# Reordering of the aggregate-reciprocal, denominator-reciprocal and final-division work between the Pool and Vector streams in the overlapped attention steps

A Trainium2 kernel in raw Bass, reviewed for correctness before it was run.

## The reference

~~~python
import numpy as np
import jax
import jax.numpy as jnp
def _softmax(x, axis=-1):
    return jax.nn.softmax(x, axis=axis)
def _gelu(x):
    return jax.nn.gelu(x, approximate=True)
def _silu(x):
    return jax.nn.silu(x)
def _sigmoid(x):
    return jax.nn.sigmoid(x)
def _layernorm(x, axis=-1, eps=1e-05):
    m = jnp.mean(x, axis=axis, keepdims=True)
    v = jnp.var(x, axis=axis, keepdims=True)
    return (x - m) / jnp.sqrt(v + eps)
def _scatter_add(tgt, idx, src, axis=0):
    return tgt.at[idx].add(src)
def _segment_sum(src, seg, n):
    return jax.ops.segment_sum(src, seg, n)
kernel_name = 'mk_macaron_d1_jaxref_r8_beb9ea'
def setup_inputs(seed: int=0):
    np.random.seed(seed)
    _w = jnp.asarray
    def _L0_attn_setup():
        import jax, jax.numpy as jnp
        import numpy as np
        D_MODEL = 128
        N_HEAD = 16
        HEAD_DIM = D_MODEL // N_HEAD
        EPS = 1e-06
        B, T = (4, 128)
        def _eml(x, agg, eps=EPS):
            return jnp.log(jnp.abs(x) + eps) - jnp.log(agg + eps)
        def _split_heads(t):
            b, s, _ = t.shape
            return t.reshape(b, s, N_HEAD, HEAD_DIM).transpose(0, 2, 1, 3)
        key = jax.random.key(seed)
        k0, k1, k2, k3 = jax.random.split(key, 4)
        x = jax.random.normal(k0, (B, T, D_MODEL), dtype=jnp.float32)
        bound = 0.1 / np.sqrt(D_MODEL)
        w_qkv = jax.random.uniform(k1, (3 * D_MODEL, D_MODEL), jnp.float32, -bound, bound)
        w_ky = jax.random.uniform(k2, (D_MODEL, D_MODEL), jnp.float32, -bound, bound)
        w_proj = jax.random.uniform(k3, (D_MODEL, D_MODEL), jnp.float32, -bound, bound)
        return {'x': x, 'w_qkv': w_qkv, 'w_ky': w_ky, 'w_proj': w_proj}
    _L0_attn_in = _L0_attn_setup()
    def _L0_ffn_setup():
        import jax, jax.numpy as jnp
        import numpy as np
        S, N, D, F, E = (256, 8, 128, 512, 8)
        STD = 0.02
        key = jax.random.key(seed)
        ks = jax.random.split(key, 5)
        x = jax.random.normal(ks[0], (S, N, D), dtype=jnp.float32)
        Wg = jax.random.normal(ks[1], (E, D), dtype=jnp.float32) * STD
        W1 = jax.random.normal(ks[2], (E, F, D), dtype=jnp.float32) * STD
        b1 = jnp.zeros((E, F), dtype=jnp.float32)
        W2 = jax.random.normal(ks[3], (E, D, F), dtype=jnp.float32) * STD
        b2 = jnp.zeros((E, D), dtype=jnp.float32)
        return {'x': x, 'Wg': Wg, 'W1': W1, 'b1': b1, 'W2': W2, 'b2': b2}
    _L0_ffn_in = _L0_ffn_setup()
    _d = {'L0_attn_x': _L0_attn_in['x'], 'L0_attn_w_qkv': _L0_attn_in['w_qkv'], 'L0_attn_w_ky': _L0_attn_in['w_ky'], 'L0_attn_w_proj': _L0_attn_in['w_proj'], 'L0_ffn_Wg': _L0_ffn_in['Wg'], 'L0_ffn_W1': _L0_ffn_in['W1'], 'L0_ffn_b1': _L0_ffn_in['b1'], 'L0_ffn_W2': _L0_ffn_in['W2'], 'L0_ffn_b2': _L0_ffn_in['b2']}
    _x0 = _d['L0_attn_x']
    _d['L0_attn_x'] = jax.random.normal(jax.random.fold_in(jax.random.key(seed), 1), (4, 512, 128), dtype=_x0.dtype)
    del _x0
    return _d
def reference(L0_attn_x, L0_attn_w_qkv, L0_attn_w_ky, L0_attn_w_proj, L0_ffn_Wg, L0_ffn_W1, L0_ffn_b1, L0_ffn_W2, L0_ffn_b2):
    def _L0_attn_ref(x, w_qkv, w_ky, w_proj):
        import jax, jax.numpy as jnp
        import numpy as np
        D_MODEL = 128
        N_HEAD = 16
        HEAD_DIM = D_MODEL // N_HEAD
        EPS = 1e-06
        B, T = (4, 128)
        def _eml(x, agg, eps=EPS):
            return jnp.log(jnp.abs(x) + eps) - jnp.log(agg + eps)
        def _split_heads(t):
            b, s, _ = t.shape
            return t.reshape(b, s, N_HEAD, HEAD_DIM).transpose(0, 2, 1, 3)
        b, t, _ = x.shape
        qkv = x @ w_qkv.T
        q, k, v = jnp.split(qkv, 3, axis=-1)
        q, k, v = (_split_heads(q), _split_heads(k), _split_heads(v))
        scale = 1.0 / np.sqrt(HEAD_DIM)
        L = jnp.einsum('bhqd,bhkd->bhqk', q, k) * scale
        mask = jnp.tril(jnp.ones((t, t), dtype=L.dtype))[None, None]
        k_y = _split_heads(x @ w_ky.T)
        L_y = jnp.einsum('bhqd,bhkd->bhqk', q, k_y) * scale
        agg = jnp.sum(jnp.exp(jnp.clip(L_y, -15.0, 15.0)) * mask, axis=-1, keepdims=True) + EPS
        r = _eml(L, agg)
        w = jax.nn.softplus(r) * mask
        A = w / (jnp.sum(w, axis=-1, keepdims=True) + EPS)
        out = jnp.einsum('bhqk,bhkd->bhqd', A, v)
        out = out.transpose(0, 2, 1, 3).reshape(b, t, D_MODEL)
        return out @ w_proj.T
    def _L0_ffn_ref(x, Wg, W1, b1, W2, b2):
        import jax, jax.numpy as jnp
        import numpy as np
        S, N, D, F, E = (256, 8, 128, 512, 8)
        STD = 0.02
        scores = jnp.einsum('snd,ed->sne', x, Wg)
        prob = jax.nn.softmax(scores, axis=-1)
        top1_idx = jnp.argmax(prob, axis=-1)
        top1_prob = jnp.take_along_axis(prob, top1_idx[..., None], axis=-1)[..., 0]
        y = jnp.zeros_like(x)
        n_experts = Wg.shape[0]
        for e in range(n_experts):
            h = jax.nn.gelu(jnp.einsum('snd,fd->snf', x, W1[e]) + b1[e], approximate=False)
            ye = jnp.einsum('snf,df->snd', h, W2[e]) + b2[e]
            mask = (top1_idx == e)[..., None]
            y = y + jnp.where(mask, ye * top1_prob[..., None], 0.0)
        return y
    x = L0_attn_x
    x = x + 0.5 * _L0_ffn_ref(_layernorm(x, axis=-1), L0_ffn_Wg, L0_ffn_W1, L0_ffn_b1, L0_ffn_W2, L0_ffn_b2)
    x = x + _L0_attn_ref(_layernorm(x, axis=-1), L0_attn_w_qkv, L0_attn_w_ky, L0_attn_w_proj)
    x = x + 0.5 * _L0_ffn_ref(_layernorm(x, axis=-1), L0_ffn_Wg, L0_ffn_W1, L0_ffn_b1, L0_ffn_W2, L0_ffn_b2)
    return x
_drawn_inputs = setup_inputs
def setup_inputs(seed=0):
    import zlib
    import numpy as np
    out = dict(_drawn_inputs(seed))
    spreads = {'L0_ffn_b1': (0.0, 0.8), 'L0_ffn_b2': (0.0, 0.457)}
    factors = {'L0_attn_w_qkv': 8.0,
     'L0_attn_w_ky': 8.0,
     'L0_attn_w_proj': 8.0,
     'L0_ffn_Wg': 2.965,
     'L0_ffn_W1': 5.925,
     'L0_ffn_W2': 5.367}
    for name, (base, spread) in spreads.items():
        noise = np.random.default_rng([zlib.crc32(name.encode()), seed]).standard_normal(out[name].shape)
        drawn = base * np.exp(spread * noise) if base else spread * noise
        out[name] = jnp.asarray(drawn.astype(out[name].dtype))
    for name, factor in factors.items():
        out[name] = (out[name] * factor).astype(out[name].dtype)
    return out
~~~

## The kernel before

This version passed the check below.

Parts that the change does not touch are left out, as marked.

~~~python
import numpy as np
import concourse.bass as bass
from concourse import mybir
from contextlib import ExitStack
P = 128
NT = 16
NB, TB = 4, 4
SEQ = TB * P
E, F = 8, 512
FC = F // P
W1_W = F + FC
RING = 4
FETCHED, FASTER = 4, 7
NS = NT + E - 1
H, HD = 16, 8
HP = H // 2
TERMS = 3
Q_TERMS = (0, 0, 1, 1, 0, 2, 1, 2)
K_TERMS = (0, 1, 0, 1, 2, 0, 2, 1)
PRODUCTS = len(Q_TERMS)
KROWS = HD * PRODUCTS
SQRT, EXP_AND_LN, GELU = 3, 6, 10
EPS = 1e-6
LN_EPS = 1e-5
SCALE = float(1.0 / np.sqrt(HD))
CLIP = 15.0 / SCALE
MASKED = -3.0e4
EXP_MOST, EXP_LEAST = float(np.exp(15.0)), float(np.exp(-15.0))
STEPS = NB * HP
LAG = HP + 4
SEG_J = ((0,), (3, 1), (2,))
SEG_N = (512, 512, 256)
SEG_MASK = (128, 0, 128)
Y_TILES = (((3, 0),), ((2, 0), (0, 384)), ((1, 0),))
Y_N = (512, 512, 256)
Y_MASK = (0, 128, 256)
Y_EXPS = (2, 6, 8)
DIRECT = (1, 2)
QUERY_PARTS = 4
QUAD = 32
PJ_BANK = 4
SLOTS = (slice(0, 2), slice(2, 4), slice(4, 6))
TWO_SLOTS = LAG
AV_BANK = 6
QV_BANK = 6
WEIGH_TILES = (0, 1, 3, 2)
AO_COL = 256
J_OFF = {0: 0, 3: 512, 1: 640, 2: 1024}
HEAD_W = 1280
STACK_DMAS = 16 * PRODUCTS
A_AT = HP - 1
R_AT = A_AT + 1
Q_AT = R_AT + 1
C_AT = LAG + HP - 1
V_AT = C_AT + 1
N_AT = LAG + HP + 1
T_AT = N_AT + 1
P_AT = T_AT + 1
X_AT = P_AT + 1
END_STEP = (NB - 1) * HP + X_AT + 2
LN_PARTS = ((0, 0, 2), (0, 2, 4), (1, 0, 1), (1, 1, 4), (2, 0, 3), (2, 3, 4))
PROJECTIONS = ((0, 0), (1, 0), (2, 0), (0, 1), (1, 1), (2, 1), (0, 2), (0, 3), (1, 2), (1, 3), (2, 2), (2, 3))
STACKS = ((0, 1), (1, 2), (2, 3), (3, 4), (4, 5), (5, 6), (6, 8), (8, 10), (10, 12))
FIRST_PROJECTIONS = 3
FIRST_ROWS = 2
LN_EARLY = (NB - 1) * HP + N_AT
TURN_AT = ((NB - 1) * HP + Q_AT + 8, (NB - 1) * HP + Q_AT + 9, STEPS + LAG - 1, (NB - 1) * HP + X_AT)
MIDDLE = (1, 2)
ROUTE_TILES = ((0, 8), (8, 16)), ((0, 8), (8, 16))
SCORE_BANKS, RANK_BANKS, INDEX_BANK, COEF_BANK = ((2, 3), (3, 2)), ((4, 5), (5, 4)), 2, 3
ROW_PARTS = ((0, 6), (6, 12), (12, 16))
TURN_BANK = ((0, 1, 0, 1), (0, 1, 0, 7), (7, 7, 0, 1))
# ... lines 73 to 82 left out
FILLS = [(kind, s - (LAG if kind else 0), g) for s in range(STEPS + LAG) for g in range(3)
# ... lines 84 to 88 left out
def dve_reads(n):
    return sum(not (by_act if kind else direct)(s, g) for kind, s, g in FILLS[:n + 1])
def exps_before(s):
    return 8 * min(s, LAG) + 2 * max(s - LAG, 0)
# ... lines 93 to 102 left out
HEADS_IN = {ao_fill(v + 3): v + 2 for v in range(0, STEPS, 2) if ao_shared(v)}
def build(nc, x_in, wattn_in, wg_in, w1_in, w2_in, b2_in, out):
    f32, bf16, u32, i32 = mybir.dt.float32, mybir.dt.bfloat16, mybir.dt.uint32, mybir.dt.int32
    ALU, ACT, AX = mybir.AluOpType, mybir.ActivationFunctionType, mybir.AxisListType.X
    ds = bass.ds
    ctx = ExitStack()
    with ctx:
        def sb(name, shape, dt=f32):
            return ctx.enter_context(nc.sbuf_tensor(name, shape, dt))
        def sem(name):
            return ctx.enter_context(nc.semaphore(name))
        X = sb("X", [P, NT, P])
# ... lines 115 to 119 left out
        REM = R1[:, 4096:5120].rearrange("p (r n) -> p r n", r=2)
        WB = R1[:, 0:5120].rearrange("p (r n) -> p r n", r=2)
        QP3 = R1[:, 5120:5888].bitcast(bf16).rearrange("p (t n) -> p t n", t=TERMS)
        AOT = R1[:, 5888:6400]
        AO = R1[:, 6400:6976].rearrange("p (i h c) -> p i h c", i=TB, h=H)
        NUM = R1[:, 6976:7488].rearrange("p (i h c) -> p i h c", i=TB, h=H)
        OT = R1[:, 7488:8000]
        QREM = OT
# ... lines 128 to 132 left out
        VS = R2[:, HEAD_W:1536].rearrange("p (k h c) -> p k h c", k=2, h=H)
# ... lines 134 to 136 left out
        QS, YS, KS = stacks[:, 0], stacks[:, 1], stacks[:, 2]
        XSF = R3[:, 0:NT * 2 * P]
        XS = XSF.rearrange("p (t d) -> p t d", t=NT)
        XT = R3[:, 18048:18048 + NT * P]
        TC = R3[:, 20992:20992 + NT * TERMS * NS // 2].bitcast(bf16)\
# ... lines 142 to 144 left out
        RH = R3[:, 22528:23552].bitcast(bf16).rearrange("p (n r) -> p n r", n=NT)
        TH = R3[:, 23552:23552 + NT * NT // 2].bitcast(bf16).rearrange("p (n t) -> p n t", n=NT)
        TI = R3[:, 23680:23680 + NT * NT].bitcast(bf16).rearrange("p (n k t) -> p n k t", n=NT, k=2)
        SH = R3[:, 23936:23936 + NT * NS // 2].bitcast(bf16).rearrange("p (n s) -> p n s", n=NT)
        HT = R3[:, 8960:9984].rearrange("p (r n) -> p r n", r=2)
# ... lines 150 to 156 left out
        mapm = T3[:, 704:704 + NS * E].rearrange("p (s e) -> p s e", s=NS)
        rt = sb("rt", [P, 6, TB * H])
        mx, cmin, ssum, posf = (T3[:, 896 + 16 * k:912 + 16 * k] for k in range(4))
        bst = T3[:, 960:968]
# ... lines 161 to 166 left out
        QT = sb("QT", [P, NT, P])
        VF = sb("V", [P, NT * H * (HD + 1) + QUAD])
        V = VF[:, 0:NT * H * (HD + 1)].rearrange("p (n h c) -> p n h c", n=NT, h=H)
        QPS = sb("QPS", [P, 2, HP, SEQ], bf16)
        QB = QPS[:, 0, :, :].rearrange("p q n -> p (q n)")[:, 0:TERMS * 2 * SEQ]\
            .rearrange("p (t n) -> p t n", t=TERMS)
        LATE = R1[:, 5888:7424].bitcast(bf16).rearrange("p (t n) -> p t n", t=TERMS)
        SP3 = (LATE, R2B[:, 0], R2B[:, 2], QB, LATE, R2B[:, 0])
        CL3 = sb("CL3", [P, 2, SEQ])
        CL = [CL3] + [R2[:, 1536 + a:1536 + a + 2 * n].rearrange("p (r n) -> p r n", r=2)
                      for a, n in ((0, 4 * P), (8 * P, 2 * P))]
        WA = sb("WA", [P, 5, P])
        WH = sb("WH", [P, 2, P])
        WG = sb("WG", [P, E])
        WC = sb("WC", [P, E])
# ... lines 182 to 185 left out
        MA = sb("MA", [P, SEQ + P])
        MB = sb("MB", [P, 5 * P], i32)
# ... lines 188 to 204 left out
        PS = ctx.enter_context(nc.psum_tensor("PS", [P, 8, 512], f32))
        rows_d = nc.dram_tensor("rows_d", (NT * P, 2 * P), f32, kind="Internal").ap()
        x_d = nc.dram_tensor("x_d", (NT * P, P), f32, kind="Internal").ap()
# ... lines 208 to 288 left out
        s_pool = sem("pool_chain")
        s_apre = sem("agg_sums_ready")
        s_arec = sem("agg_reciprocals_ready")
        s_dpre = sem("last_denominator_part_ready")
        s_den = sem("denominators_summed")
# ... lines 294 to 304 left out
        WCOL = (0, 2, 3)
# ... lines 306 to 416 left out
        def _(pool):
# ... lines 418 to 536 left out
            def third_term(m):
                pool.wait_ge(s_mid, m + 1)
                pool.tensor_tensor(term_of(m, 2), REM[:, m % 2, :], term_of(m, 1), ALU.subtract).then_inc(s_lo, 1)
            def agg_sums(b):
                pool.wait_ge(s_e, exps_before((b + 1) * HP))
                if b:
                    pool.wait_ge(s_asum, directs_before((b + 1) * HP))
                a = agg[:, :, :, b * HP:(b + 1) * HP].rearrange("p i par s -> p (i par) s")
                by_pair = [rt[:, k, :].rearrange("p (i s) -> p i s", s=HP) for k in range(2)]
                link(pool.tensor_scalar(by_pair[0], a, 2.0, 5 * EPS, ALU.mult, ALU.add))
                pool.tensor_scalar(by_pair[1], a, 3 * EPS, None, ALU.add).then_inc(s_apre, 1)
            def scale_q(b):
                t4 = rt[:, 1, :]
                pool.wait_ge(s_arec, b + 1)
                link(pool.tensor_scalar(t4, t4, SCALE, None, ALU.mult))
                for i in range(TB):
                    q = QT[:, b * TB + i, :].rearrange("p (par d pair) -> p par d pair", par=2, d=HD)
                    r = spread(t4[:, i * H:(i + 1) * H].rearrange(
                        "p (par o pair) -> p par o pair", par=2, o=1), 2, HD)
                    pool.tensor_tensor(q, q, r, ALU.mult).then_inc(s_qsc, 1)
            def query_part(b, part):
                t0, t4, s_, u_, p_, den = (rt[:, j, :] for j in range(6))
                if part == 0:
                    link(pool.tensor_scalar(s_, t0, EPS, None, ALU.mult))
                    link(pool.tensor_tensor(u_, s_, s_, ALU.mult))
                    link(pool.tensor_scalar(p_, u_, 1.0 / 9.0, 1.0 / 7.0, ALU.mult, ALU.add))
                    return
                link(pool.tensor_tensor(p_, p_, u_, ALU.mult))
                link(pool.tensor_scalar(p_, p_, (1.0 / 5.0, 1.0 / 3.0, 1.0)[part - 1], None, ALU.add))
                if part == 3:
                    link(pool.tensor_tensor(p_, p_, s_, ALU.mult))
                    pool.tensor_scalar(ckf(b), p_, 2.0, None, ALU.mult).then_inc(s_ck, 1)
            def value_sums(b):
                if b == 0:
                    for i in (2, 3, 8):
                        pool.wait_ge(s_stk[i], STACK_DMAS)
                    pool.wait_ge(s_vc, NT)
                else:
                    pool.wait_ge(s_cv, b)
                of = [V[:, b * TB + i, :, 0:HD] for i in range(3)]
                pool.tensor_tensor(VS[:, 0], of[0], of[1], ALU.add).then_inc(s_vs1, 1)
                pool.wait_ge(s_vs1, b + 1)
                pool.tensor_tensor(VS[:, 1], VS[:, 0], of[2], ALU.add).then_inc(s_vs, 1)
            def key_counts(b):
                pool.wait_ge(s_ck, b + 1)
                if b:
                    pool.wait_ge(s_num, b)
                den = rt[:, 5, :]
                seen_h = spread(seen[:, :].rearrange("p (n o) -> p n o", o=1), 2, H)
                link(pool.tensor_tensor(den.rearrange("p (i h) -> p i h", i=TB), ck[:, b % 2, :, :],
                                        seen_h, ALU.mult))
                if b == NB - 1:
                    pool.tensor_scalar(den, den, EPS, None, ALU.add).then_inc(s_dpre, 1)
                else:
                    link(pool.tensor_scalar(den, den, EPS, None, ALU.add))
            def scaled_q_terms(b):
                pool.wait_ge(s_qrem, b + 1)
                if b:
                    pool.wait_ge(s_qps, STACK_DMAS * b)
                pool.tensor_copy(QP3[:, 1, :], QREM).then_inc(s_qmid, 1)
                pool.wait_ge(s_qmid, b + 1)
                pool.tensor_tensor(QP3[:, 2, :], QREM, QP3[:, 1, :], ALU.subtract).then_inc(s_qlo, 1)
            def normalise(b):
                aof = AO.rearrange("p i h c -> p (i h) c")
                numf = NUM.rearrange("p i h c -> p (i h) c")
                pool.wait_ge(s_vp, b + 1)
                pool.wait_ge(s_ao, HP * (b + 1))
                if b == NB - 1:
                    pool.tensor_tensor(numf, numf, aof[:, :, 0:HD], ALU.add).then_inc(s_sum, 1)
                    return
                den = rt[:, 5, :]
                pool.tensor_tensor(den, den, aof[:, :, HD], ALU.add).then_inc(s_den, 1)
                link(pool.tensor_tensor(numf, numf, aof[:, :, 0:HD], ALU.add))
                pool.wait_ge(s_drec, b + 1)
                pool.tensor_tensor(numf, numf, spread(den.rearrange("p (n o) -> p n o", o=1), 2, HD),
                                   ALU.mult).then_inc(s_num, 1)
            def clip_and_mask(s, g):
                n = directs_before(s) + g
                pool.wait_ge(s_exq, n)
                link(pool.tensor_scalar(CL[g][:, :, :], CL[g][:, :, :], EXP_MOST, EXP_LEAST, ALU.min, ALU.max))
                if g == 1:
                    diagonal = CL[1][:, :, 2 * P:4 * P].rearrange("p r (j k) -> p r j k", j=2)
                    pattern = [[0, 2], [0, 2], [-1, P]]
                else:
                    diagonal = CL[2][:, :, P:2 * P]
                    pattern = [[0, 2], [-1, P]]
                pool.affine_select(out=diagonal, in_=diagonal, compare_op=ALU.is_ge, fill=0.0, base=0,
                                   pattern=pattern, channel_multiplier=1).then_inc(s_clip, 1)
            def lower_triangle(v):
                pool.wait_ge(s_ln, 2 * v + 2)
                diagonal = weights(v)[:, :, J_OFF[2]:J_OFF[2] + P]
                pool.affine_select(out=diagonal, in_=diagonal, compare_op=ALU.is_ge, fill=0.0, base=0,
                                   pattern=[[0, 2], [1, P]], channel_multiplier=-1).then_inc(s_low, 1)
            def terms(s):
                m = s - 1 + FIRST_PROJECTIONS
                if s == 1:
                    second_term(2)
                    third_term(2)
                if 0 < s < A_AT:
                    second_term(m)
                    third_term(m)
                elif s == A_AT:
                    second_term(m)
                elif s == R_AT:
                    third_term(m - 1)
                    second_term(m)
                elif s == Q_AT:
                    third_term(m - 1)
                    second_term(m)
                    third_term(m)
            for s in range(END_STEP):
                if 0 < s - LAG <= STEPS - LAG:
                    lower_triangle(s - LAG - 1)
                for b in range(NB):
                    at = s - b * HP
                    if at == (R_AT if b else A_AT):
                        agg_sums(b)
                    if at == R_AT and not LAG <= s < STEPS:
                        scale_q(b)
                    if at == Q_AT + (b in MIDDLE):
                        scaled_q_terms(b)
                    if at == (C_AT - 4 if b else C_AT - 5):
                        value_sums(b)
                    if at == V_AT:
                        key_counts(b)
                    if at == N_AT and s >= STEPS:
                        normalise(b)
                terms(s)
                for b in range(NB):
                    at = s - b * HP
                    if b in MIDDLE:
                        if at in (Q_AT + 2, Q_AT + 3, Q_AT + 4, Q_AT + 6):
                            query_part(b, min(at - Q_AT - 2, QUERY_PARTS - 1))
                    elif at == Q_AT:
                        for part in range(QUERY_PARTS):
                            query_part(b, part)
                if LAG <= s < STEPS:
                    for g in DIRECT:
                        clip_and_mask(s, g)
                    for b in range(NB):
                        at = s - b * HP
                        if at == R_AT:
                            scale_q(b)
                        if at == N_AT:
                            normalise(b)
            last_inverse(1, (NB - 1) * TB)
            pool.wait_ge(s_pa, TB * STEPS)
            scaled_differences(1)
            slot_experts(1)
            gather(1)
            scatter_back(1)
        @block.scalar
        def _(act):
            def tables(number):
                act.add_instruction(mybir.InstLoadActFuncSet(
                    name=nc.get_next_instruction_name(), act_func_set_id=number,
                    engine=mybir.EngineType.Activation, ins=[], outs=[]))
            def deviations(part):
                _, b0, b1 = LN_PARTS[part]
                act.wait_ge(s_var, part + 1)
                act.activation(lnt[:, 1, b0 * TB:b1 * TB], lnt[:, 0, b0 * TB:b1 * TB], ACT.Sqrt)\
                    .then_inc(s_std, 1)
            def copy_xnt(k, b0, b1, xnt):
                for g in range(b0, b1):
                    act.wait_ge(s_tp, NB * k + g + 1)
                    act.activation(xnt[:, g * SEQ:(g + 1) * SEQ], PS[:, TURN_BANK[k][g], :], ACT.Copy)\
                        .then_inc(s_xnt, 1)
            def normal_rows(n0, n1, norms):
                act.wait_ge(s_nb, norms)
                for n in range(n0, n1):
                    act.activation(XN1[:, n, :], X[:, n, :], ACT.Identity, bias=shift[:, n:n + 1],
                                   scale=lnt[:, 2, n:n + 1]).then_inc(s_xn, 1)
            def gelu(r, s, k):
                act.wait_ge(s_up, s + (r * NS + 1))
                for c in range(FC):
                    if c == 0 and (not isinstance(s, int) or s >= 2):
                        act.wait_ge(s_dn, s + (r * NS - 1))
                    last = act.activation(HT[:, k % 2, c * P:(c + 1) * P],
                                          PS[:, k % 2, c * P:(c + 1) * P], ACT.Gelu,
                                          bias=W1[:, k, F + c:F + c + 1])
                last.then_inc(s_h, 1)
            def ffn(r):
                act.wait_ge(s_shr, r + 1)
                act.activation(ex, ex, ACT.Exp).then_inc(s_ex, 1)
                act.wait_ge(s_th, r + 1)
                act.activation(TI[:, :, 0, :], TH, ACT.Identity, scale=number[:, 0:1]).then_inc(s_tin, 1)
                act.wait_ge(s_pos, r + 1)
                for k in range(RING):
                    e = act.value_load(emap[0:1, k:k + 1], min_val=0, max_val=E - 1)
                    act.dma_start(W1[:, k, :], w1_in[ds(e, 1), :, :].rearrange("o p n -> p (o n)"))\
                        .then_inc(s_w1[k], 16)
                tables(GELU)
                for k in range(RING):
                    gelu(r, k, k)
                with act.Fori(1, NS // RING) as g:
                    for k in range(RING):
                        gelu(r, g * RING + k, k)
                for s in range(NS // RING * RING, NS):
                    gelu(r, s, s % RING)
            tables(SQRT)
            copy_xnt(0, 0, 2, XNT1)
            deviations(0)
            act.dma_start(W2, w2_in).then_inc(s_w2, 16)
            copy_xnt(0, 2, 4, XNT1)
            normal_rows(0, 2, 1)
            deviations(1)
            normal_rows(2, 8, 1)
            normal_rows(8, 16, 2)
            tables(EXP_AND_LN)
            ffn(0)
            def first_term(m):
                u, c = m // 2, m % 2
                act.wait_ge(s_pj, m + 1)
# ... lines 750 to 785 left out
            def after(s):
# ... lines 787 to 794 left out
                if FIRST_ROWS <= s < NT // 2:
                    q_rows(s)
                if not LAG <= s < STEPS - 1:
                    late(s)
            def late(s):
# ... lines 800 to 845 left out
            for s in range(END_STEP):
                v = s - LAG
                if LAG <= s < STEPS:
                    for b in MIDDLE:
                        if s - b * HP == Q_AT + 1:
                            scaled_q(b)
                    if leaving(v) is not None:
                        av_out(leaving(v))
                    if v:
# ... lines 855 to 862 left out
                else:
                    if s > STEPS and leaving(v) is not None:
                        av_out(leaving(v))
                    if 1 <= v <= STEPS:
# ... lines 867 to 889 left out
        def _(dve):
# ... lines 891 to 910 left out
            def inverse(part):
                k, b0, b1 = LN_PARTS[part]
                var, std, inv, tmp = (lnt[:, j, b0 * TB:b1 * TB] for j in range(4))
                dve.wait_ge(s_std, part + 1)
                link(dve.reciprocal(inv, std))
                link(dve.tensor_tensor(tmp, inv, inv, ALU.mult))
                link(dve.tensor_tensor(tmp, tmp, var, ALU.mult))
# ... lines 918 to 968 left out
            def slot_map(r):
# ... lines 970 to 994 left out
                link(dve.reduce_sum(ssum, ex, axis=AX))
                link(dve.reciprocal(ssum, ssum))
                link(dve.tensor_scalar(coef[:, :], ssum, 0.5, None, ALU.mult))
                link(dve.tensor_copy(parts[:, 0, :], coef[:, :]))
# ... lines 999 to 1061 left out
            dve.wait_ge(s_std, 2)
            dve.reciprocal(lnt[:, 2, 2 * TB:], lnt[:, 1, 2 * TB:]).then_inc(s_linv, 1)
            route_scores(0, 1)
            route_ranks(0, 1)
# ... lines 1066 to 1085 left out
            layer_norm(2, XN2)
            for b in range(1, NB):
                reloaded(b)
            variance(3)
            remainder(0)
            inverse(3)
            remainder(1)
            for m in range(2):
                last_term(m)
            normal_rows(3, XN2)
            def clip_scores(s, g):
                n = Y_N[g]
                dve.wait_ge(s_pa, 6 * s + 2 * (g + 1))
                if s:
                    dve.wait_ge(s_e, exps_before(s - 1) + Y_EXPS[g])
                mask = MA[:, Y_MASK[g]:Y_MASK[g] + n].rearrange("p (o n) -> p o n", o=1)
                dve.scalar_tensor_tensor(
                    out=CL[g][:, :, :], in0=PS[:, SLOTS[slot(a_fill(s, g))], 0:n], scalar=-CLIP,
                    in1=spread(mask, 1, 2), op0=ALU.max, op1=ALU.min).then_inc(s_read, 1)
            def abs_scores(v, g):
                n, at = SEG_N[g], 512 * g
                dve.wait_ge(s_pb, 6 * v + 2 * (g + 1))
                if v == 2 and g == 0:
                    for i in (2, 3, 4, 5, 8):
                        dve.wait_ge(s_stk[i], STACK_DMAS)
                elif v >= 3:
                    dve.wait_ge(s_av, TB * ((v - 3) // 2) + (1, 3, 4)[g])
                mask = MB[:, SEG_MASK[g]:SEG_MASK[g] + n].rearrange("p (o n) -> p o n", o=1)
                dve.tensor_tensor(
                    weights(v)[:, :, at:at + n].bitcast(i32),
                    PS[:, SLOTS[slot(b_fill(v, g))], 0:n].bitcast(i32),
                    spread(mask, 1, 2), ALU.bitwise_and).then_inc(s_read, 1)
            def direct_sums(s, g):
                dve.wait_ge(s_clip, directs_before(s) + g)
                for i, at in Y_TILES[g]:
                    last = dve.reduce_sum(agg[:, i, :, s:s + 1].rearrange("p r o -> p (r o)"),
                                          CL[g][:, :, at:at + (i + 1) * P], axis=AX)
                last.then_inc(s_asum, 1)
            def heads_out(v):
                dve.wait_ge(s_aotp, v // 2 + 1)
                w = 2 * (HD + 1)
                bank = ao_bank(v)
                for par in range(2):
                    at = v % HP * (HD + 1) + par * HP * (HD + 1)
                    dve.tensor_copy(
                        AO.rearrange("p i h c -> p i (h c)")[:, :, at:at + w],
                        PS[:, bank, AO_COL:AO_COL + TB * 2 * w].rearrange("p (i r) -> p i r", i=TB)
                        [:, :, par * w:(par + 1) * w]).then_inc(s_ao, 1)
            def v_prefix(b):
                dve.wait_ge(s_cv, b + 1)
                dve.wait_ge(s_ck, b + 1)
                if b:
                    dve.wait_ge(s_ot, b)
                dve.tensor_tensor(NUM.rearrange("p i h c -> p (i h) c"),
                                  PS[:, 7, :].rearrange("p (h c) -> p h c", c=HD),
                                  over_e(ckf(b), HD), ALU.mult).then_inc(s_vp, 1)
            def scaled_q_terms(b):
                if b not in MIDDLE:
                    dve.wait_ge(s_qt, b + 1)
                    if b:
                        dve.wait_ge(s_qps, STACK_DMAS * b)
                    dve.tensor_copy(QP3[:, 0, :], PS[:, 7, :]).then_inc(s_qhi, 1)
                dve.wait_ge(s_qhi, b + 1)
                dve.tensor_tensor(QREM, PS[:, 7, :], QP3[:, 0, :], ALU.subtract).then_inc(s_qrem, 1)
            def after(s):
                for b in range(NB):
                    at = s - b * HP
                    if at == R_AT:
                        dve.wait_ge(s_apre, b + 1)
                        dve.reciprocal(rt[:, 0:2, :], rt[:, 0:2, :]).then_inc(s_arec, 1)
                    if at == Q_AT and b not in MIDDLE:
                        scaled_q_terms(b)
                m = s - 1 + FIRST_PROJECTIONS
                if s == 1:
                    remainder(2)
                    dve.wait_ge(s_c, 9)
                    for t in range(FIRST_ROWS):
                        v_rows(t)
                if s and m < len(PROJECTIONS):
                    remainder(m)
                if FIRST_ROWS < s <= NT // 2:
                    v_rows(s - 1)
                for b in range(NB):
                    at = s - b * HP
                    if at == V_AT:
                        v_prefix(b)
                    if b == NB - 1 and at == N_AT:
                        dve.wait_ge(s_dpre, 1)
                        dve.wait_ge(s_ao, HP * NB)
                        den = rt[:, 5, :]
                        link(dve.tensor_tensor(den, den, AO.rearrange("p i h c -> p (i h) c")[:, :, HD],
                                               ALU.add))
                        dve.reciprocal(den, den).then_inc(s_drec, 1)
                        numf = NUM.rearrange("p i h c -> p (i h) c")
                        dve.wait_ge(s_sum, 1)
                        dve.wait_ge(s_drec, NB)
                        dve.tensor_tensor(numf, numf, over_e(den, HD), ALU.mult).then_inc(s_num, 1)
                    if b and at == X_AT:
                        residual(b)
                        moments(b)
            def residual(b):
                dve.wait_ge(s_pr, b + 1)
                xb = X[:, b * TB:(b + 1) * TB, :]
                dve.tensor_tensor(xb, PS[:, 7, :].rearrange("p (n d) -> p n d", n=TB), xb,
                                  ALU.add).then_inc(s_xr, 1)
                dve.wait_ge(s_xr, b + 1)
            def den_reciprocal(b):
                dve.wait_ge(s_den, b + 1)
                dve.reciprocal(rt[:, 5, :], rt[:, 5, :]).then_inc(s_drec, 1)
            def full_step(s):
                v = s - LAG
                abs_scores(v, 0)
                for b in MIDDLE:
                    if s - b * HP == Q_AT + 1:
                        scaled_q_terms(b)
                if v:
                    direct_sums(s - 1, 1)
                for b in range(NB - 1):
                    if s - b * HP == N_AT + 1:
                        den_reciprocal(b)
                if v and s % HP == 0:
                    direct_sums(s - 1, 2)
                clip_scores(s, 0)
                between(s, 0)
                abs_scores(v, 1)
                if v and s % HP:
                    direct_sums(s - 1, 2)
                between(s, 1)
                if leaving(v) is not None:
                    heads_out(leaving(v))
                after(s)
            def between(s, g):
                for b in range(NB):
                    at = s - b * HP
                    if g == 0 and at == N_AT + 1 and b < NB - 1 and s >= STEPS:
                        den_reciprocal(b)
                    if b == 0 and at == X_AT + 1:
                        if g == 0:
                            residual(b)
                        if g == 1:
                            moments(b)
            for s in range(END_STEP):
                v = s - LAG
                if v == 1:
                    dve.wait_ge(s_lo, 12)
                if LAG <= s < STEPS:
                    full_step(s)
                    continue
                if s == STEPS:
                    direct_sums(s - 1, 1)
                    direct_sums(s - 1, 2)
                for g in range(3):
                    if 0 <= v < STEPS:
                        abs_scores(v, g)
                    if g == 2 and leaving(v) is not None:
                        heads_out(leaving(v))
                    if s < STEPS:
                        clip_scores(s, g)
                    between(s, g)
                after(s)
                if s == LN_EARLY - 1:
                    variance(4)
                if s == LN_EARLY:
                    inverse(4)
                    route_scores(1, 0)
            variance(5)
            route_ranks(1, 0)
            dve.wait_ge(s_std, 6)
            dve.reciprocal(lnt[:, 2, (NB - 1) * TB:], lnt[:, 1, (NB - 1) * TB:]).then_inc(s_linv, 1)
            route_scores(1, 1)
            route_ranks(1, 1)
            ffn(1)
        @block.tensor
        def _(pe):
            def turn(k, g):
                if k == 0:
                    pe.wait_ge(s_x[g], 16)
                if k == 2:
                    pe.wait_ge(s_xr, g + 1)
                if g >= 2 and k < 2:
                    pe.wait_ge(s_xnt, NB * k + g - 1)
                for j in range(TB):
                    n = g * TB + j
                    if k == 1:
                        pe.wait_ge(s_xn, NT + n + 1)
                    last = pe.transpose(PS[:, TURN_BANK[k][g], j * P:(j + 1) * P],
                                        (XN2 if k == 1 else X)[:, n, :], ident[:, :])
                last.then_inc(s_tp, 1)
            def gate(r, i, n0, n1):
                for n in range(n0, n1):
                    if n % TB == 0:
                        pe.wait_ge(s_xnt, 2 * NB * r + n // TB + 1)
                    last = pe.matmul(PS[:, SCORE_BANKS[r][i], n * E:(n + 1) * E], XNT1[:, n * P:(n + 1) * P],
                                     WC[:, :], start=True, stop=True)
                if n1 == ROUTE_TILES[r][i][1]:
# ... lines 1281 to 1468 left out
            def weighed_t(v):
                pe.wait_ge(s_aot, v // 2 + 1)
                if not ao_shared(v):
                    idle_products(3, AV_BANK)
                if ao_shared(v):
# ... lines 1474 to 1493 left out
            def after(s):
# ... lines 1495 to 1505 left out
                for b in range(NB):
                    at = s - b * HP
                    if at == Q_AT:
# ... lines 1509 to 1514 left out
                        last.then_inc(s_qt, 1)
                if not LAG <= s < STEPS - 1:
                    late(s)
            def late(s):
                for b in range(NB):
                    at = s - b * HP
                    if at == T_AT:
                        pe.wait_ge(s_num, b + 1)
                        for i in range(TB):
                            last = pe.transpose(PS[:, 7, i * P:(i + 1) * P],
                                                NUM[:, i, :, :].rearrange("p h c -> p (h c)"), ident[:, :])
                        last.then_inc(s_ot, 1)
                    if at == P_AT:
# ... lines 1528 to 1532 left out
            for s in range(END_STEP):
# ... lines 1534 to 1546 left out
                for g in range(3):
                    if g == 2 and s == LN_EARLY:
                        idle_products(3, RANK_BANKS[1][0])
                    if LAG <= s < STEPS:
                        scores_b(v, g)
                        if g == 0 and leaving(v) is not None:
                            weigh(leaving(v), 2)
                            weigh(leaving(v), 3)
                        if g == 0 and s % 2 == 0 and s > LAG:
                            late(s - 1)
                        if g == 2 and leaving(v + 1) is not None:
                            weigh(leaving(v + 1), 1)
                        scores_a(s, g)
                        if g == 1 and s % 2:
                            late(s - 1)
                        if g == 1 and leaving(v) is not None:
                            weighed_t(leaving(v))
                        if g == 1 and leaving(v + 1) is not None:
                            weigh(leaving(v + 1), 0)
                    else:
                        if g == 2 and leaving(v) is not None:
                            weighed_t(leaving(v))
                        if 0 <= v < STEPS:
                            scores_b(v, g)
                        if g == 0 and leaving(v) is not None:
                            weigh(leaving(v), 2)
                            weigh(leaving(v), 3)
                        if g == 0 and leaving(v + 1) is not None:
                            weigh(leaving(v + 1), 0)
                        if s == 2 and g == 2:
                            project(1 + FIRST_PROJECTIONS)
                        if s < STEPS:
                            scores_a(s, g)
                        if g == 2 and leaving(v + 1) is not None:
                            weigh(leaving(v + 1), 1)
                    if s % HP == C_AT % HP and 0 <= s - C_AT < STEPS:
# ... lines 1583 to 1613 left out
def kernel(L0_attn_x, L0_attn_w_qkv, L0_attn_w_ky, L0_attn_w_proj, L0_ffn_Wg, L0_ffn_W1, L0_ffn_b1,
# ... lines 1615 to 1636 left out
    args = [nc.dram_tensor(n, a.shape, mybir.dt.from_np(a.dtype), kind="ExternalInput").ap()
            for n, a in arrays.items()]
    out = nc.dram_tensor("out", (NT * P, P), mybir.dt.float32, kind="ExternalOutput").ap()
# ... lines 1640 to 1643 left out
~~~

## The change

In the steps where both score passes overlap, Pool and Vector hand small per-batch results back and forth, and each handover can stall the clipping and summing pipeline. The change puts Pool's aggregate sums behind its clip work and moves the Vector reciprocal for the middle batches to the next step. It also splits Pool's normalisation so that the division by the denominator comes one step later. Vector's second direct sum then has one fixed place in every full step, and the denominator reciprocal goes near the end of its step. The arithmetic is meant to stay the same.

~~~diff
--- before.py
+++ after.py
@@ -606,8 +606,13 @@
                     return
                 den = rt[:, 5, :]
                 pool.tensor_tensor(den, den, aof[:, :, HD], ALU.add).then_inc(s_den, 1)
                 link(pool.tensor_tensor(numf, numf, aof[:, :, 0:HD], ALU.add))
+                if s >= STEPS:
+                    divide(b)
+            def divide(b):
+                den = rt[:, 5, :]
+                numf = NUM.rearrange("p i h c -> p (i h) c")
                 pool.wait_ge(s_drec, b + 1)
                 pool.tensor_tensor(numf, numf, spread(den.rearrange("p (n o) -> p n o", o=1), 2, HD),
                                    ALU.mult).then_inc(s_num, 1)
             def clip_and_mask(s, g):
@@ -648,9 +653,9 @@
                 if 0 < s - LAG <= STEPS - LAG:
                     lower_triangle(s - LAG - 1)
                 for b in range(NB):
                     at = s - b * HP
-                    if at == (R_AT if b else A_AT):
+                    if at == (R_AT if b else A_AT) and not LAG <= s < STEPS:
                         agg_sums(b)
                     if at == R_AT and not LAG <= s < STEPS:
                         scale_q(b)
                     if at == Q_AT + (b in MIDDLE):
@@ -675,11 +680,14 @@
                         clip_and_mask(s, g)
                     for b in range(NB):
                         at = s - b * HP
                         if at == R_AT:
+                            agg_sums(b)
                             scale_q(b)
                         if at == N_AT:
                             normalise(b)
+                        if at == N_AT + 1:
+                            divide(b)
             last_inverse(1, (NB - 1) * TB)
             pool.wait_ge(s_pa, TB * STEPS)
             scaled_differences(1)
             slot_experts(1)
@@ -1149,11 +1157,10 @@
                 dve.tensor_tensor(QREM, PS[:, 7, :], QP3[:, 0, :], ALU.subtract).then_inc(s_qrem, 1)
             def after(s):
                 for b in range(NB):
                     at = s - b * HP
-                    if at == R_AT:
-                        dve.wait_ge(s_apre, b + 1)
-                        dve.reciprocal(rt[:, 0:2, :], rt[:, 0:2, :]).then_inc(s_arec, 1)
+                    if at == R_AT and b not in MIDDLE:
+                        agg_reciprocals(b)
                     if at == Q_AT and b not in MIDDLE:
                         scaled_q_terms(b)
                 m = s - 1 + FIRST_PROJECTIONS
                 if s == 1:
@@ -1182,8 +1189,11 @@
                         dve.tensor_tensor(numf, numf, over_e(den, HD), ALU.mult).then_inc(s_num, 1)
                     if b and at == X_AT:
                         residual(b)
                         moments(b)
+            def agg_reciprocals(b):
+                dve.wait_ge(s_apre, b + 1)
+                dve.reciprocal(rt[:, 0:2, :], rt[:, 0:2, :]).then_inc(s_arec, 1)
             def residual(b):
                 dve.wait_ge(s_pr, b + 1)
                 xb = X[:, b * TB:(b + 1) * TB, :]
                 dve.tensor_tensor(xb, PS[:, 7, :].rearrange("p (n d) -> p n d", n=TB), xb,
@@ -1195,23 +1205,23 @@
             def full_step(s):
                 v = s - LAG
                 abs_scores(v, 0)
                 for b in MIDDLE:
+                    if s - b * HP == R_AT + 1:
+                        agg_reciprocals(b)
                     if s - b * HP == Q_AT + 1:
                         scaled_q_terms(b)
                 if v:
                     direct_sums(s - 1, 1)
+                clip_scores(s, 0)
+                between(s, 0)
+                abs_scores(v, 1)
+                if v:
+                    direct_sums(s - 1, 2)
+                between(s, 1)
                 for b in range(NB - 1):
                     if s - b * HP == N_AT + 1:
                         den_reciprocal(b)
-                if v and s % HP == 0:
-                    direct_sums(s - 1, 2)
-                clip_scores(s, 0)
-                between(s, 0)
-                abs_scores(v, 1)
-                if v and s % HP:
-                    direct_sums(s - 1, 2)
-                between(s, 1)
                 if leaving(v) is not None:
                     heads_out(leaving(v))
                 after(s)
             def between(s, g):
~~~

## The check

The check is the build for the chip, then a run in the instruction-level simulator with its race detector on. The run must end, and the outputs must be finite and agree with the reference within bounds. The ways it can end:

A. it passes
B. a data race: two accesses to the same memory (SBUF, PSUM or DRAM) that nothing orders, a PSUM bank conflict among them
C. a semaphore race: a wait that different increments can meet, or an increment or clear that is not ordered with a wait and can change what the wait sees
D. deadlock or hang: instructions wait on each other for ever, whether the build finds the cycle, the simulator stops, or the run times out
E. NaN or inf turns up in an output or on the way
F. wrong values: finite, but they differ from the reference by more than the check allows
G. a read of memory that was never written or still holds another tile's data, or an access out of bounds
H. the build refuses the kernel: no space, an operand or instruction that the hardware rules do not allow, or a check of the builder such as low-precision accumulation
I. the chip stops the program with an error

## The review, before the run

The constants are HP=8, LAG=12, STEPS=32, R_AT=8, Q_AT=9, V_AT=20, N_AT=21, T_AT=22. Full steps are s=12..31. `leaving` is not shown; `HEADS_IN` and the step counts fit v-3 for odd v, which is assumed below.

**Call counts.**
- `agg_sums`: b=0 at s=7 and b=3 at s=32 take the early branch. b=1 at 16 and b=2 at 24 take the late one. Each runs once.
- `agg_reciprocals`: b=0 and b=3 run in `after` at 8 and 32. b=1 and b=2 run in `full_step` at 17 and 25. `s_arec` still reaches 1..4 in order.
- `divide`: b=0 at 22 and b=1 at 30 run in the full-step block. b=2 runs inside `normalise` at 37, since `s >= STEPS`. b=3 returns earlier and DVE divides.
- The `s` in `normalise` is the loop variable of the enclosing Pool function, so it resolves.
- `den_reciprocal`: 22, 30, and 38 through `between`. Each runs once.

**Deadlock, aggregate path (least trusted).** At the end of step 16 Pool waits in `scale_q(1)` for `s_arec >= 2`. DVE now supplies that in step 17, after `abs_scores(5, 0)`.
- That call needs `s_pb >= 32` and `s_av >= 5`.
- The first `weigh` of pair (2,3) falls in PE step 16. The pair's last mask is `lower_triangle(3)`, at the top of Pool step 16, before the stall.
- PE's `scores_b(5,0)` needs its score slot drained. With three rotating slots that is the ACT exp of (16,1), which depends on `direct_sums(15,1)`.
- None of this needs Pool step 17.
- The Q transposes that need the scaled rows come in PE `after(17)`, behind all fills of step 17. No cycle; b=2 at 24/25 has the same shape.

**Deadlock, aggregate wait.** `agg_sums(1)` needs `s_e >= 104` and all eight direct sums of steps 12..15. The last is `direct_sums(15, 2)`, now after `abs_scores(4, 1)`. Pool has already issued `clip_and_mask(16, ...)`, so it no longer holds the clip back. Non-boundary steps already used this DVE order.

**Deadlock, division.** `normalise(0)` at 21 needs `s_ao >= 8`, from `heads_out(6)` in DVE step 21. DVE's reciprocal at the end of step 22 needs `s_den` from Pool step 21 and `s_clip` through (21,2), issued before `normalise`. Pool's `divide(0)` follows the clips of step 22. PE first waits for `s_num >= 1` in `late(22)`, at g=1 of step 23. Step 30/31 matches for b=1.

**Buffers.**
- `rt[:, 0:2]`: Pool writes it, then `s_apre`, DVE inverts, `s_arec`, Pool reads. `query_part(1, 0)` reads it at 19. `agg_sums(2)` overwrites it at 24, after `query_part(1, 3)` at 23. Safe.
- `rt[:, 5]`: `divide(0)` reads it at 22. `key_counts(1)` at 28 waits `s_num`. Safe.
- `NUM`: the add is linked before `divide` reads it. PE waits `s_num`, and `v_prefix(1)` waits `s_ot`. Safe.
- `AO`: `heads_out(8)` overwrites it in step 23. The denominator read is covered by `s_den`. The linked numerator add precedes `clip_and_mask(22,1)`, whose `s_clip` DVE takes in `direct_sums(22,1)` first. PE's `s_num` wait before `weighed_t(8)` orders it as well. Safe.
- `CL[2]`: the later direct sum still increments `s_asum` in the same order, and ACT's rewrite must already follow that count in the ordinary steps.
- `agg`: columns are indexed by step, so nothing is reused.
- Bank 7: the NUM transposes still follow `s_num`, which follows `s_vp`. Relative order is unchanged.

**Semaphores.** `s_read` order stays `abs_scores(v,0)`, `clip_scores(s,0)`, `abs_scores(v,1)`, so `dve_reads` still matches. No increment gains a second producer.

**Numerics and build.** Operands, shapes and dtypes are the same. No allocation is added. Helpers defined later in the function are closures called only in the loops.

The remaining doubt is the omitted PE and ACT waits, which might rely on a moved instruction for ordering.

A 90%, B 3%, C 1%, D 4%, E 0.3%, F 1%, G 0.3%, H 0.3%, I 0.1%.

Forecast: A.

## The result

The version passed the check. It also gave the right result on a Trainium2 chip.

## An earlier try

An earlier version of this change failed with a data race:

~~~text
RaceCondition: Single-core race (core 0)
READ(rt) without proper synchronization with prior op WRITE(rt) which is Pool instruction #96, but this READ is only synchronized with Pool instructions through #94.
Prior Instruction I-786 :  PL TensorScalarPtr wait:S[exp_summed]>=64 out=[dt.float32@rt_set:[[384, 128], [1, 64]]] in=[dt.float32@agg_set:[[256, 128], [32, 8], [1, 8]], 2, 0.0000049999999999999996] op0=AluOpType.mult reverse0=False op1=AluOpType.add reverse1=False apply_transpose=False is_tensor_scalar_addr=False is_scalar_tensor_tensor=False is_tensor_tensor_scan=False negate_second_output=False  update:S[pool_chain]++1
Current Instruction I-3456 : DVE Reciprocal wait:S[agg_sums_ready]>=1 out=[dt.float32@rt_set:[[384, 128], [1, 128]]] in=[dt.float32@rt_set:[[384, 128], [1, 128]]]  update:S[agg_reciprocals_ready]++1
~~~

From that version to this one:

~~~diff
--- before.py
+++ after.py
@@ -648,19 +648,19 @@
                 elif s == Q_AT:
                     third_term(m - 1)
                     second_term(m)
                     third_term(m)
             for s in range(END_STEP):
                 if 0 < s - LAG <= STEPS - LAG:
                     lower_triangle(s - LAG - 1)
                 for b in range(NB):
                     at = s - b * HP
-                    if at == A_AT and b == 0 or at == R_AT and not LAG <= s < STEPS:
+                    if at == (R_AT if b else A_AT) and not LAG <= s < STEPS:
                         agg_sums(b)
                     if at == R_AT and not LAG <= s < STEPS:
                         scale_q(b)
                     if at == Q_AT + (b in MIDDLE):
                         scaled_q_terms(b)
                     if at == (C_AT - 4 if b else C_AT - 5):
                         value_sums(b)
                     if at == V_AT:
                         key_counts(b)
~~~

## Which parts matter

Each of these was run through the same check:

- the change without its part at lines 652 to 679 (from `if at == (R_AT if b else A_AT):`) of the kernel before: passed the check

## Why

**Who calls `agg_sums`, and how often.** This is the place where a shown run failed. The passing version guards the early call with `if at == (R_AT if b else A_AT) and not LAG <= s < STEPS:`. The late call sits in the `LAG <= s < STEPS` block under `if at == R_AT:`. With HP=8, R_AT=8 and full steps 12 to 31, the early branch takes b=0 at s=7 and b=3 at s=32. The late block takes b=1 at s=16 and b=2 at s=24. Each batch is summed once.

The earlier try wrote `at == A_AT and b == 0 or at == R_AT and not LAG <= s < STEPS`. For b=0 this holds at s=7, and again at s=8, since 8 is not a full step. The second call rewrites `rt[:, 0]` after `s_apre` has already reached 1.

DVE's reciprocal for b=0, in `after(8)`, waits only for that 1. Nothing holds it behind the second write. The report fits: the Pool write waits `exp_summed` >= 64, which is `exps_before(8)`. The reader waits `agg_sums_ready` >= 1 and is ordered only through Pool #94, while the write is #96. That #94 ends the first call and #96 begins the second is inferred, because `second_term` is left out.

**The aggregate handover.** Pool writes `rt[:, 0:2]` and raises `s_apre`. `agg_reciprocals` waits `s_apre` >= b+1, inverts and raises `s_arec`, and `scale_q` waits for that. With one call per batch the counts 1 to 4 match.

For b=1 the waiter is Pool, at the end of its step 16. The holder is DVE, which reaches the reciprocal in step 17 behind `abs_scores(5, 0)`. That call needs `s_av` >= 5. If pairs leave as the visible code suggests, the last Pool mask that this can need is `lower_triangle(3)`, at the top of Pool step 16, before the stall.

**Where the sums stand.** The run without the part at lines 652 to 679 kept `agg_sums` before the clips and passed. There Pool waits at the top of step 16 for `direct_sums(15, 2)`, which DVE now runs after `abs_scores(4, 1)`. DVE takes no step-16 clip before step 17, and the pass shows that no cycle formed. Neither Pool's later sums nor DVE's old `s % HP == 0` placement is therefore needed for the check.

**The split division.** For b=0, `normalise` raises `s_den` at step 21. DVE's `den_reciprocal` follows in step 22, and `divide` waits `s_drec` at the end of Pool step 22. `rt[:, 5]` is not rewritten until `key_counts(1)` at 28, behind `s_num`. PE's transposes of `NUM` in `late` follow `pe.wait_ge(s_num, b + 1)`.

Batch 2 reaches N_AT at 37, outside the block that calls `divide`, so `if s >= STEPS:` must call it. Without that line `s_num` would not reach 3 and PE would wait for ever (not run). Without the guard, b=0 and b=1 would be divided twice (not run).

**The direct sums.** In steps off the HP boundary `direct_sums(s - 1, 2)` already followed `abs_scores(v, 1)`. The order of `s_asum` and `s_read` increments is unchanged, so the counts of their waiters still hold.

**Not settled.** The division split and the DVE moves were not run alone. The bodies of `link` and `leaving` and most ACT and PE waits are left out. For those the pass with the race detector on is the evidence.

## On a chip

The version also gave the right result on a Trainium2 chip, so the pass is not left to the simulator alone. One correct result does not show every timing; the Trainium skill's page "VectorE: DVE Perf Modes" states that a same-engine read after write with no semaphore can read stale data on the Vector engine. In the moved code the dependent values pass through `s_apre`, `s_arec`, `s_den`, `s_drec` and `link`, whose body is left out.

## The review in hindsight

The forecast was right. The deciding step was the first one, "Call counts". It worked out each batch's step number for `agg_sums`, `agg_reciprocals`, `divide` and `den_reciprocal`, and found that "Each runs once."

That is the property the earlier try lacked: its guard let b=0 through at both s=7 and s=8. The same count on that version would have shown the second write to `rt` before any run.

The review gave least trust to a deadlock on the aggregate path. The path was well chosen, though the earlier failure on it was a data race from a repeated call. The review closed the deadlock with step numbers, and the run without the move of `agg_sums` passed as well. No real flaw stands out.

## What to carry to other kernels

When a call moves from one branch of an unrolled schedule to another, list for every batch the steps at which each guard is true, and confirm that the guards together fire exactly once. Include the batches at the edges, whose steps lie outside the overlapped range. A producer that runs twice can rewrite a buffer after its ready semaphore has met the consumer's wait; in the earlier try the race detector reported the second write.
